# A change to a kernel

A Trainium2 kernel in raw Bass. Each change is traced through the code before it is run; then its result is given, and at the end why.

## The inputs

From the reference program:

~~~python
kernel_name = 'mk_vit_tower_postln_d1_tok_img1024_r4_bcb6dd'
~~~

The reference program's inputs, by name, type and shape:

~~~text
x: float32 [16, 3, 96, 96]
L0_tok_W: float32 [256, 768]
L0_tok_b: float32 [256]
L0_tok_cls_token: float32 [1, 1, 256]
L0_tok_pos_embedding: float32 [1, 37, 256]
L0_attn_ln1_g: float32 [256]
L0_attn_ln1_b: float32 [256]
L0_attn_ln2_g: float32 [256]
L0_attn_ln2_b: float32 [256]
L0_attn_q_U: float32 [256, 16, 48]
L0_attn_q_V: float32 [16, 48, 16]
L0_attn_q_b: float32 [16, 16]
L0_attn_k_U: float32 [256, 16, 48]
L0_attn_k_V: float32 [16, 48, 16]
L0_attn_k_b: float32 [16, 16]
L0_attn_v_U: float32 [256, 16, 48]
L0_attn_v_V: float32 [16, 48, 16]
L0_attn_v_b: float32 [16, 16]
L0_attn_out_U: float32 [256, 192]
L0_attn_out_V: float32 [192, 256]
L0_attn_out_b: float32 [256]
L0_attn_fc1_U: float32 [256, 128]
L0_attn_fc1_V: float32 [128, 1024]
L0_attn_fc1_b: float32 [1024]
L0_attn_fc2_U: float32 [1024, 128]
L0_attn_fc2_V: float32 [128, 256]
L0_attn_fc2_b: float32 [256]
L0_ffn_gate_w: float32 [15, 256]
L0_ffn_fc1_w: float32 [15, 512, 256]
L0_ffn_fc1_b: float32 [15, 512]
L0_ffn_geglu_mult: float32 [15, 256]
L0_ffn_fc2_w: float32 [15, 256, 256]
L0_ffn_fc2_b: float32 [15, 256]
L0_ffn_s_fc1_w: float32 [1024, 256]
L0_ffn_s_fc1_b: float32 [1024]
L0_ffn_s_geglu_mult: float32 [512]
L0_ffn_s_fc2_w: float32 [256, 512]
L0_ffn_s_fc2_b: float32 [256]
~~~

## The kernel

This version passes the check below. Parts that the changes do not touch are left out, as marked.

~~~python
from contextlib import ExitStack
import numpy as np
import concourse.bass as bass
from concourse import mybir
F32 = mybir.dt.float32
F32R = mybir.dt.float32r
BF16 = mybir.dt.bfloat16
ACT = mybir.ActivationFunctionType
ALU = mybir.AluOpType
AX = mybir.AxisListType
P = 128
B, CH, IMG, PATCH = 16, 3, 96, 16
NPATCH = (IMG // PATCH) ** 2
S = NPATCH + 1
T = B * S
NH = 2
HB = B // NH
HT = T // NH
HP = HB * NPATCH
D = 256
DC = D // P
KP = CH * PATCH * PATCH // P
H, DH, R = 16, 16, 48
HC = P // DH
R_OUT, RO = 192, 96
R_MLP = 128
FI = 4 * D
FIC = FI // P
E, TOPK, F, FS = 15, 3, 256, 512
NS = FS // F
NE = NS + E
W1C, W2C = DC * 2 * F, F // P * D
SMALL = 3 * (F // P)
EXP_COLS = W1C + W2C + SMALL
G3 = 3
NG = (H + G3 - 1) // G3
PAIRS = B // 2
QB = 64
QROWS = QB + S
PSLOT = (0, 1, 2, 4, 5, 3)
TT = 5
LAST = T - (TT - 1) * P
SQ = 32
NQ = P // SQ
QT = HT // NQ
TPAD = TT * P
EPS = 1e-5
OP_BANK = (0, 4)
HM_BANK, Z2_BANK, MO_BANK = 6, 4, 2
WARMS = 9
GATE_STEPS = 9
LOG_COLS = 20
_v = 0
def _col(n):
    global _v
    _v += n
    return _v - n
C_TOKB, C_POS, C_CLS = _col(DC), _col(DC * S), _col(DC)
C_LN1G, C_LN1B, C_LN2G, C_LN2B = _col(DC), _col(DC), _col(DC), _col(DC)
C_QB, C_KB, C_VB, C_OUTB = _col(DC), _col(DC), _col(DC), _col(DC)
C_FC1B, C_FC2B = _col(FIC), _col(DC)
NVEC = _v
_v = 0
C_ID, C_ONES, C_SEL, C_BLK, C_GRP, C_CAUS = _col(P), _col(P), _col(NQ * P), _col(HC), _col(DC * G3), _col(HC * S)
NCST = _v
def vit_tower_kernel(nc, patches, tok_w, vecs, csts, ut, vblk, out_u, out_v, fc1_u, fc1_v, fc2_u, fc2_v,
                     gate, experts, b2, out, comb_dram):
    ctx = ExitStack()
    with ctx:
        def sb(name, shape, dt=F32):
            return ctx.enter_context(nc.sbuf_tensor(name, shape, dt))
        def sem(name):
            return ctx.enter_context(nc.semaphore(name))
# ... lines 74 to 119 left out
        lg = sb("lg", [P, TT, LOG_COLS])
# ... lines 121 to 128 left out
        x_hi = sb("x_hi", [P, DC, T], F32R)
        x_lo = sb("x_lo", [P, DC, T], F32R)
        stage = sb("stage", [P, 2, EXP_COLS])
        small = sb("small", [P, 2, SMALL])
        w_hi = sb("w_hi", [P, 2, W1C + W2C], F32R)
        w_lo = sb("w_lo", [P, 2, W1C + W2C], F32R)
        cb = sb("cb", [P, 2, T])
        ones_t = sb("ones_t", [P, HT])
        t1 = sb("t1", [P, 2, HT])
        t2 = sb("t2", [P, 2, HT])
        a_hi = sb("a_hi", [P, 4, HT], F32R)
        a_lo = sb("a_lo", [P, 4, HT], F32R)
        at = 2 * 2 * DC * HC * S
# ... lines 142 to 145 left out
        gel = pt_mem[:, FIC * HT:(FIC + 2) * HT].rearrange("p (j t) -> p j t", j=2)
        z1 = tw_mem[:, 0:T].rearrange("p (n t) -> p n t", n=NH)
        z2 = tw_mem[:, T:2 * T].rearrange("p (n t) -> p n t", n=NH)
        ps = ctx.enter_context(nc.psum_tensor("ps", [P, 8, 512], F32))
# ... lines 150 to 154 left out
        ld_cb = [sem("ld_cb0"), sem("ld_cb1")]
# ... lines 156 to 168 left out
        z1_mm, z1_done, hm_mm, hm_done = sem("z1_mm"), sem("z1_done"), sem("hm_mm"), sem("hm_done")
        z2_mm, z2_done, mo_mm, mo_done = sem("z2_mm"), sem("z2_done"), sem("mo_mm"), sem("mo_done")
        lg_mm, gt, top_done = sem("lg_mm"), sem("gate_chain"), sem("top_done")
        gt_exp = sem("gate_exp")
        xs_hi, xs_lo = sem("xs_hi"), sem("xs_lo")
        w1_hi_done, w2_hi_done, w1_lo_done, w2_lo_done = sem("w1_hi"), sem("w2_hi"), sem("w1_lo"), sem("w2_lo")
        small_done = sem("small_done")
        g_mm, x_mm, gel_done, t1_done, t2_done = sem("g_mm"), sem("x_mm"), sem("gel_done"), sem("t1_done"), sem("t2_done")
        ah_done, al_done, y_mm = sem("ah_done"), sem("al_done"), sem("y_mm")
        y_done = sem("y_done")
        class Norm:
            def __init__(self, name, *banks):
                self.banks = banks
                self.mean, self.cen, self.sq = sem(name + "_mean"), sem(name + "_cen"), sem(name + "_sq")
                self.var, self.sd, self.rs = sem(name + "_var"), sem(name + "_sd"), sem(name + "_rs")
                self.bc, self.out, self.aff = sem(name + "_bc"), sem(name + "_out"), sem(name + "_aff")
        ln1, ln2, ln3, ln4 = Norm("ln1", 6, 7), Norm("ln2", 2, 3), Norm("ln3", 0, 1), Norm("ln4", 4, 5)
        VAR = 384
        def half(t, n):
            return t[:, :, n * HT:(n + 1) * HT]
        def mm(o, w, x, start=True, stop=True):
            return nc.tensor.matmul(o, w, x, start=start, stop=stop)
        def weight3(w, o, w_h, w_l, x_h, x_l, first, last):
            mm(o, w(w_h), x_h, start=first, stop=False)
            mm(o, w(w_h), x_l, start=False, stop=False)
            return mm(o, w(w_l), x_h, start=False, stop=last)
        def over_pairs(fori, turn):
            turn(0, 0, 3)
            with fori(0, 2) as i:
                turn(i * 2 + 1, 1, 3)
                turn(i * 2 + 2, 0, 3)
            turn(5, 1, 2)
            turn(6, 0, 1)
            turn(7, 1, 0)
        def keys_block(eng, p, par, u, c):
            return eng.tensor_tensor(
                kblk[:, par, u, c],
                kT[:, c, bass.ds(p * (2 * S) + u * S, S)].unsqueeze(1).to_broadcast([P, HC, S]),
                cst[:, C_BLK:C_BLK + HC].unsqueeze(2).to_broadcast([P, HC, S]), ALU.mult)
        def after(eng, semaphore, count):
            if not (isinstance(count, int) and count == 0):
                eng.wait_ge(semaphore, count)
        def over_experts(fori, expert):
            expert(0, 0, 0)
            expert(1, 1, 0)
            with fori(0, (NE - 3) // 2) as i:
                expert(i * 2 + 2, 0, i + 1)
                expert(i * 2 + 3, 1, i + 1)
            expert(NE - 1, 0, (NE - 1) // 2)
        PROJ_BANK = (4, 5, 6, 7, 0, 1, 4, 5, 6, 7, 4, 5)
        block = ctx.enter_context(nc.Block())
        @block.sync
        def _(sp):
            for k in range(KP):
                sp.dma_start(tw_sb[:, k], tok_w[:, k]).then_inc(ld_patch[k], 16)
                sp.dma_start(pt_sb[:, k], patches[:, k]).then_inc(ld_patch[k], 16)
            sp.dma_start(vec[:, :], vecs).then_inc(ld_vec, 16)
            sp.dma_start(cst[:, :], csts).then_inc(ld_cst, 16)
            for i in range(3):
                sp.dma_start(ut_sb[:, i], ut[:, i]).then_inc(ld_qkv[i], 16)
                sp.dma_start(vb_sb[:, i], vblk[:, i]).then_inc(ld_qkv[i], 16)
            sp.dma_start(ou_sb[:, :], out_u).then_inc(ld_out, 16)
# ... lines 231 to 237 left out
            def load_expert(e, par):
                if not (isinstance(e, int) and e < 2):
                    sp.wait_ge(small_done, e - 1)
                sp.dma_start(stage[:, par], experts[bass.ds(e * P, P), :]).then_inc(ld_exp[par], 16)
            for e in range(4):
                load_expert(e, e % 2)
            sp.wait_ge(gt, GATE_STEPS)
            for q in range(4):
                rows = comb_dram.rearrange("e (t q c) -> e t q c", q=4, c=32)[:, :, q, :]
                sp.dma_start(rows, combT[32 * q:32 * q + NE, :, :]).then_inc(st_comb, 16)
            sp.wait_ge(st_comb, 64)
            def load_weights(e, par):
                sp.wait_ge(t2_done, 4 * (e - 1))
                sp.dma_start(cb[:, par], comb_dram[bass.ds(e, 1), 0:T].to_broadcast([P, T])) \
                    .then_inc(ld_cb[par], 16)
            with sp.Fori(0, (NE - 5) // 2) as i:
                for par in range(2):
# ... lines 255 to 261 left out
            for n in range(NH):
                for c in range(DC):
                    sp.wait_ge(ln4.out, DC * n + c + 1)
                    sp.dma_start(out[c * P:(c + 1) * P, n * HT:(n + 1) * HT], sq[:, n, c]).then_inc(st_out, 16)
            sp.wait_ge(st_out, 16 * NH * DC)
        @block.gpsimd
        def _(pool):
            def stage_keys(p, par):
                if not (isinstance(p, int) and p < 2):
                    pool.wait_ge(s_mm, p - 1)
                for u, c in ((0, 0), (0, 1), (1, 0)):
                    keys_block(nc.gpsimd, p, par, u, c).then_inc(staged, 1)
            def stage_values(p, par):
                if isinstance(p, int):
                    pool.wait_ge(vt_done, 2 if p < PAIRS // 2 else 4)
                if not (isinstance(p, int) and p < 2):
                    pool.wait_ge(v_mm, p - 1)
                for c in range(DC):
                    for u in range(2):
                        pool.tensor_tensor(
                            vst[:, par, c, u].rearrange("p (r s) -> p r s", r=G3),
                            vT[:, c, bass.ds(p * (2 * S) + u * S, S)].unsqueeze(1).to_broadcast([P, G3, S]),
                            cst[:, C_GRP + c * G3:C_GRP + (c + 1) * G3].unsqueeze(2).to_broadcast([P, G3, S]),
                            ALU.mult).then_inc(v_staged, 1)
            pool.wait_ge(ld_cst, 16)
            pool.wait_ge(k_done, 2)
# ... lines 288 to 291 left out
            stage_keys(2, 0)
            def turn(p, par, ahead):
                if ahead >= 3:
                    stage_keys(p + 3, 1 - par)
                if ahead >= 2:
                    stage_values(p + 2, par)
                if isinstance(p, int) and p == 0:
                    pool.wait_ge(k_done, 4)
                    pool.wait_ge(vt_done, 4)
            over_pairs(pool.Fori, turn)
            for n in range(NH):
                pool.wait_ge(op_done, DC * (n + 1))
                pool.tensor_tensor(half(hs, n), half(h0, n), half(h1, n), ALU.add).then_inc(sum_done, 1)
            def split_lo(e, par, turn):
                pool.wait_ge(w1_hi_done, e + 1)
                if not (isinstance(e, int) and e < 2):
                    pool.wait_ge(x_mm, 4 * (e - 1))
                pool.tensor_tensor(w_lo[:, par, 0:W1C], stage[:, par, 0:W1C],
                                   w_hi[:, par, 0:W1C].bitcast(F32), ALU.subtract).then_inc(w1_lo_done, 1)
                pool.wait_ge(w2_hi_done, e + 1)
                if not (isinstance(e, int) and e < 2):
                    pool.wait_ge(y_mm, 4 * (e - 1))
                pool.tensor_tensor(w_lo[:, par, W1C:W1C + W2C], stage[:, par, W1C:W1C + W2C],
                                   w_hi[:, par, W1C:W1C + W2C].bitcast(F32), ALU.subtract).then_inc(w2_lo_done, 1)
                pool.tensor_copy(small[:, par], stage[:, par, W1C + W2C:EXP_COLS]).then_inc(small_done, 1)
            over_experts(pool.Fori, split_lo)
        @block.scalar
        def _(act):
            def squares(ln, n):
                act.wait_ge(ln.cen, n + 1)
                nc.scalar.activation(sq[:, n], xc[:, n], ACT.Square).then_inc(ln.sq, 1)
            def std(ln, n):
                act.wait_ge(ln.var, n + 1)
                nc.scalar.activation(sd[:, n], ps[:, ln.banks[n], VAR:VAR + QT], ACT.Sqrt,
                                     bias=eps_t[:, 0:1]).then_inc(ln.sd, 1)
            def warm(function):
                i = next(warms)
                nc.scalar.activation(warm_t[:, i:i + 1], eps_t[:, 0:1], function).then_inc(warmed, 1)
            warms = iter(range(WARMS))
            def affine_act(ln, n, gamma, beta):
                for c in range(DC):
                    act.wait_ge(ln.out, DC * n + c + 1)
                    nc.scalar.activation(xn[:, c, n * HT:(n + 1) * HT], sq[:, n, c], ACT.Identity,
                                         bias=vec[:, beta + c:beta + c + 1],
                                         scale=vec[:, gamma + c:gamma + c + 1]).then_inc(ln.aff, 1)
            def w1_hi(e, par, turn):
                act.wait_ge(ld_exp[par], 16 * (turn + 1))
                if not (isinstance(e, int) and e < 2):
                    act.wait_ge(x_mm, 4 * (e - 1))
                nc.scalar.activation(w_hi[:, par, 0:W1C], stage[:, par, 0:W1C], ACT.Copy).then_inc(w1_hi_done, 1)
            def w2_hi(e, par, turn):
                if not (isinstance(e, int) and e < 2):
                    act.wait_ge(y_mm, 4 * (e - 1))
                nc.scalar.activation(w_hi[:, par, W1C:W1C + W2C], stage[:, par, W1C:W1C + W2C],
                                     ACT.Copy).then_inc(w2_hi_done, 1)
            act.wait_ge(ld_vec, 16)
            act.wait_ge(init_done, 2)
            warm(ACT.Sqrt)
            squares(ln1, 0)
            squares(ln1, 1)
            std(ln1, 0)
            std(ln1, 1)
            for i in range(3):
                act.wait_ge(wt_mm, i + 1)
                nc.scalar.activation(wqkv[:, i].rearrange("p c d -> p (c d)"), ps[:, i, :], ACT.Copy) \
                    .then_inc(cmp_done, 1)
            affine_act(ln1, 0, C_LN1G, C_LN1B)
            affine_act(ln1, 1, C_LN1G, C_LN1B)
            def projection_out(n, dst, bias, done, first):
                for c in range(DC):
                    act.wait_ge(pr_mm, first + c + 1)
                    nc.scalar.activation(dst[:, c, n * HT:(n + 1) * HT], ps[:, PROJ_BANK[first + c], 0:HT],
                                         ACT.Identity, bias=vec[:, bias + c:bias + c + 1]).then_inc(done, 1)
            def stage_queries(p, par):
                if not (isinstance(p, int) and p < 2):
                    act.wait_ge(s_mm, p - 1)
                nc.scalar.activation(qst[:, par], qT[:, :, bass.ds(p * (2 * S), 2 * S)], ACT.Copy) \
                    .then_inc(q_staged, 1)
            def exps(p, par):
                act.wait_ge(s_cen, p + 1)
                if not (isinstance(p, int) and p < 2):
                    act.wait_ge(tr_mm, p - 1)
                    act.wait_ge(s_sum, p - 1)
                nc.scalar.activation(prob[0:QROWS, par], dsc[0:QROWS, par], ACT.Exp,
                                     scale=DH ** -0.5).then_inc(s_exp, 1)
            def context_out(p):
                act.wait_ge(ct_mm, p + 1)
                nc.scalar.activation(
                    cT[:, :, bass.ds(p * (2 * S), 2 * S)].rearrange("p c (u s) -> p c u s", u=2),
                    ps[:, 7, 256:256 + DC * P].rearrange("p (c u s) -> p c u s", c=DC, u=2)[:, :, :, 0:S],
                    ACT.Copy).then_inc(ct_done, 1)
# ... lines 383 to 394 left out
            act.wait_ge(q_done, 4)
            def turn(p, par, ahead):
                act.wait_ge(tr_mm, p + 1)
                after(act, pv_mm, p)
# ... lines 399 to 421 left out
            def mlp_gelu(g):
                f = g % FIC
                act.wait_ge(hm_mm, g + 1)
                nc.scalar.activation(hm[:, f], ps[:, HM_BANK + g % 2, 0:HT], ACT.Gelu_apprx_tanh,
                                     bias=vec[:, C_FC1B + f:C_FC1B + f + 1]).then_inc(hm_done, 1)
            for g in range(NH * FIC):
                mlp_gelu(g)
# ... lines 429 to 439 left out
                if g == 12:
                    squares(ln3, 0)
            warm(ACT.Sqrt)
            std(ln3, 0)
            def input_hi(n):
                for c in range(DC):
                    act.wait_ge(ln3.aff, DC * n + c + 1)
                    nc.scalar.activation(x_hi[:, c, n * HT:(n + 1) * HT], h3[:, c, n * HT:(n + 1) * HT],
                                         ACT.Copy).then_inc(xs_hi, 1)
            input_hi(0)
            squares(ln3, 1)
            std(ln3, 1)
            warm(ACT.Gelu)
            input_hi(1)
            def act_hi(k, u):
                act.wait_ge(t2_done, k + 1)
                if not (isinstance(k, int) and k < 4):
                    act.wait_ge(y_mm, k - 3)
                nc.scalar.activation(a_hi[:, u], t2[:, u % 2], ACT.Copy).then_inc(ah_done, 1)
            def expert(e, par, turn):
                for u in range(4):
                    k = e * 4 + u
                    j = u % 2
                    act.wait_ge(g_mm, k + 1)
                    if not (isinstance(k, int) and k < 2):
                        act.wait_ge(t1_done, k - 1)
                    if u == 0:
                        act.wait_ge(small_done, e + 1)
                    nc.scalar.activation(gel[:, u % 2], ps[:, 4 + 2 * (u % 2), 0:HT], ACT.Gelu,
                                         bias=small[:, par, j:j + 1]).then_inc(gel_done, 1)
                    if not (isinstance(k, int) and k == 0):
                        act_hi(k - 1, (u - 1) % 4)
                    if isinstance(k, int) and k == 3:
                        act.wait_ge(gt, 2)
                        nc.scalar.activation(lg[:, :, 0:E], lg[:, :, 0:E], ACT.Exp).then_inc(gt_exp, 1)
                        warm(ACT.Gelu)
                    more = not (isinstance(e, int) and (e == 0 or e == NE - 1))
                    if u == 0 and more:
                        w1_hi(e + 1, 1 - par, turn + par)
                    if u == 2 and more:
                        w2_hi(e + 1, 1 - par, turn + par)
            over_experts(act.Fori, expert)
            act_hi(4 * NE - 1, 3)
            warm(ACT.Sqrt)
            squares(ln4, 0)
            squares(ln4, 1)
            std(ln4, 0)
            std(ln4, 1)
        @block.vector
        def _(dve):
            nc.vector.memset(fill[:, :], 0.0).then_inc(fill_done, 1)
            nc.vector.memset(eps_t[:, :], EPS).then_inc(init_done, 1)
            nc.vector.memset(ones_t[:, :], 1.0).then_inc(init_done, 1)
            nc.vector.memset(comb[:, :, :], 1.0).then_inc(init_done, 1)
            nc.vector.memset(lg[:, :, :], -1.0).then_inc(init_done, 1)
            dve.wait_ge(ld_cst, 16)
            nc.vector.tensor_copy(ident_bf[:, :], cst[:, C_ID:C_ID + S]).then_inc(init_done, 1)
# ... lines 497 to 499 left out
            for c in range(DC):
                hv = h0[:, c, :].rearrange("p (b s) -> p b s", b=B)
                nc.vector.tensor_scalar(hv[:, :, 0], pos[:, c, 0:1].to_broadcast([P, B]),
                                        vec[:, C_CLS + c:C_CLS + c + 1], None, ALU.add).then_inc(emb_done, 1)
            for n in range(NH):
                for c in range(DC):
                    dve.wait_ge(emb_mm, 2 * n + c + 1)
                    hv = h0[:, c, :].rearrange("p (b s) -> p b s", b=B)
                    nc.vector.scalar_tensor_tensor(
# ... lines 509 to 511 left out
                        pos[:, c, 1:S].unsqueeze(1).to_broadcast([P, HB, NPATCH]),
                        ALU.add, ALU.add).then_inc(emb_done, 1)
            def centre(ln, n, src):
                dve.wait_ge(ln.mean, n + 1)
                nc.vector.tensor_tensor(
                    xc[:, n], half(src, n),
                    ps[:, ln.banks[n], 0:HT].unsqueeze(1).to_broadcast([P, DC, HT]),
                    ALU.subtract).then_inc(ln.cen, 1)
            def inverse_std(ln, n):
                dve.wait_ge(ln.sd, n + 1)
                nc.vector.reciprocal(rs[:, n], sd[:, n]).then_inc(ln.rs, 1)
            def scale(ln, n):
                dve.wait_ge(ln.bc, n + 1)
                for c in range(DC):
                    nc.vector.tensor_tensor(sq[:, n, c], xc[:, n, c], ps[:, ln.banks[n], 0:HT],
                                            ALU.mult).then_inc(ln.out, 1)
            centre(ln1, 0, h0)
            centre(ln1, 1, h0)
# ... lines 530 to 536 left out
            def keys_out(n):
                for c in range(DC):
                    g = 6 * n + 2 + c
                    dve.wait_ge(pr_mm, g + 1)
                    nc.vector.tensor_scalar(kT[:, c, n * HT:(n + 1) * HT], ps[:, PROJ_BANK[g], 0:HT],
                                            vec[:, C_KB + c:C_KB + c + 1], None, ALU.add).then_inc(k_done, 1)
            def by_head(par):
                return ps[0:QROWS, 2 * par:2 * par + 2, 0:HC * S].rearrange("p c (h s) -> p c h s", h=HC)
            def maxima(p, par):
                dve.wait_ge(s_mm, p + 1)
                nc.vector.tensor_reduce(mx[0:QROWS, par].rearrange("p (c h) -> p c h", c=DC), by_head(par),
                                        AX.X, ALU.max).then_inc(s_max, 1)
            def centred(p, par):
                if not (isinstance(p, int) and p < 2):
                    dve.wait_ge(s_exp, p - 1)
                dve.wait_ge(s_max, p + 1)
                nc.vector.tensor_tensor(
                    dsc[0:QROWS, par].rearrange("p (c h) s -> p c h s", c=DC), by_head(par),
                    mx[0:QROWS, par].rearrange("p (c h) -> p c h", c=DC).unsqueeze(3)
                    .to_broadcast([QROWS, DC, HC, S]), ALU.subtract).then_inc(s_cen, 1)
            def sums(p, par):
                dve.wait_ge(s_exp, p + 1)
                nc.vector.tensor_reduce(sm[0:QROWS, par], prob[0:QROWS, par], AX.X, ALU.add).then_inc(s_sum, 1)
                dve.wait_ge(s_sum, p + 1)
                nc.vector.reciprocal(rsm[0:QROWS, par], sm[0:QROWS, par]).then_inc(s_rec, 1)
            def key_block(p, par):
                if not (isinstance(p, int) and p < 2):
                    dve.wait_ge(s_mm, p - 1)
                keys_block(nc.vector, p, par, 1, 1).then_inc(k11_staged, 1)
# ... lines 566 to 576 left out
            def attention_out(n):
                for c in range(DC):
                    dve.wait_ge(op_mm, 2 * n + c + 1)
                    nc.vector.scalar_tensor_tensor(
                        h1[:, c, n * HT:(n + 1) * HT], ps[:, OP_BANK[n] + c, 0:HT],
                        vec[:, C_OUTB + c:C_OUTB + c + 1],
                        h0[:, c, n * HT:(n + 1) * HT], ALU.add, ALU.add).then_inc(op_done, 1)
            def turn(p, par, ahead):
                if ahead >= 3:
                    key_block(p + 3, 1 - par)
# ... lines 587 to 593 left out
                nc.vector.tensor_tensor(
                    cx[0:QROWS], ps[0:QROWS, 7, 0:D].rearrange("p (h d) -> p h d", h=H),
                    rsm[0:QROWS, par].unsqueeze(2).to_broadcast([QROWS, H, DH]), ALU.mult).then_inc(cx_done, 1)
                if ahead >= 2:
                    centred(p + 2, par)
# ... lines 599 to 606 left out
            def mlp_out(n):
                for c in range(DC):
                    dve.wait_ge(mo_mm, 2 * n + c + 1)
                    nc.vector.scalar_tensor_tensor(
                        hs[:, c, n * HT:(n + 1) * HT], ps[:, MO_BANK + c, 0:HT], vec[:, C_FC2B + c:C_FC2B + c + 1],
                        hs[:, c, n * HT:(n + 1) * HT], ALU.add, ALU.add).then_inc(mo_done, 1)
            def z1_out(n):
                dve.wait_ge(z1_mm, n + 1)
                nc.vector.tensor_copy(z1[:, n], ps[:, n, 0:HT]).then_inc(z1_done, 1)
            def z2_out(n):
                dve.wait_ge(z2_mm, n + 1)
                nc.vector.tensor_copy(z2[:, n], ps[:, Z2_BANK + n, 0:HT]).then_inc(z2_done, 1)
# ... lines 619 to 623 left out
            z2_out(0)
            dve.wait_ge(sum_done, NH)
            mlp_out(0)
            centre(ln3, 0, hs)
# ... lines 628 to 630 left out
            def scale_h3(n):
                dve.wait_ge(ln3.bc, n + 1)
                for c in range(DC):
                    nc.vector.tensor_tensor(h3[:, c, n * HT:(n + 1) * HT], xc[:, n, c], ps[:, ln3.banks[n], 0:HT],
                                            ALU.mult).then_inc(ln3.aff, 1)
            def input_lo(n):
                for c in range(DC):
                    dve.wait_ge(xs_hi, DC * n + c + 1)
                    nc.vector.tensor_tensor(x_lo[:, c, n * HT:(n + 1) * HT], h3[:, c, n * HT:(n + 1) * HT],
                                            x_hi[:, c, n * HT:(n + 1) * HT].bitcast(F32),
                                            ALU.subtract).then_inc(xs_lo, 1)
            scale_h3(0)
            centre(ln3, 1, hs)
            input_lo(0)
            inverse_std(ln3, 1)
            scale_h3(1)
            input_lo(1)
            def link(ins):
                ins.then_inc(gt, 1)
            def softmax_start():
                dve.wait_ge(lg_mm, 1)
                lps = ps[:, 3, 0:TT * 16].rearrange("p (t e) -> p t e", t=TT)[:, :, 0:E]
                link(nc.vector.tensor_reduce(g1[:, :], lps, AX.X, ALU.max))
                dve.wait_ge(gt, 1)
                link(nc.vector.tensor_tensor(lg[:, :, 0:E], lps, g1[:, :].unsqueeze(2).to_broadcast([P, TT, E]),
                                             ALU.subtract))
            def softmax_end():
                dve.wait_ge(gt_exp, 1)
                link(nc.vector.tensor_reduce(g1[:, :], lg[:, :, 0:E], AX.X, ALU.add))
                dve.wait_ge(gt, 3)
                link(nc.vector.reciprocal(g2[:, :], g1[:, :]))
                dve.wait_ge(gt, 4)
                link(nc.vector.tensor_tensor(lg[:, :, 0:E], lg[:, :, 0:E],
                                             g2[:, :].unsqueeze(2).to_broadcast([P, TT, E]), ALU.mult))
                dve.wait_ge(gt, 5)
                for t in range(TT):
                    nc.vector.max(top[:, t], lg[:, t]).then_inc(top_done, 1)
            def select():
                dve.wait_ge(top_done, TT)
                nc.vector.memset(top[:, :, TOPK:8], -1.0).then_inc(top_done, 1)
                link(nc.vector.tensor_reduce(g1[:, :], top[:, :, 0:TOPK], AX.X, ALU.add))
                dve.wait_ge(top_done, TT + 1)
                for t in range(TT):
                    nc.vector.match_replace(rep[:, t], top[:, t], lg[:, t], 0.0).then_inc(top_done, 1)
            def renorm():
                dve.wait_ge(gt, 6)
                nc.vector.tensor_scalar(g2[:, :], g1[:, :], 1e-20, None, ALU.add).then_inc(top_done, 1)
                dve.wait_ge(top_done, 2 * TT + 2)
                link(nc.vector.reciprocal(g1[:, :], g2[:, :]))
                nc.vector.tensor_tensor(rep[:, :, 0:E], lg[:, :, 0:E], rep[:, :, 0:E], ALU.subtract) \
                    .then_inc(top_done, 1)
                dve.wait_ge(gt, 7)
                dve.wait_ge(top_done, 2 * TT + 3)
                link(nc.vector.tensor_tensor(comb[:, :, NS:NE], rep[:, :, 0:E],
                                             g1[:, :].unsqueeze(2).to_broadcast([P, TT, E]), ALU.mult))
                dve.wait_ge(gt, 8)
                link(nc.vector.transpose(combT[:, :, :].rearrange("p t c -> p (t c)"),
                                         comb[:, :, :].rearrange("p t c -> p (t c)")))
            routing = {2: softmax_start, 3: softmax_end, 4: select, 5: renorm}
            def act_lo(k, u):
                dve.wait_ge(ah_done, k + 1)
                nc.vector.tensor_tensor(a_lo[:, u], t2[:, u % 2], a_hi[:, u].bitcast(F32),
                                        ALU.subtract).then_inc(al_done, 1)
            def expert(e, par, turn):
                for u in range(4):
                    k = e * 4 + u
                    n, j = u // 2, u % 2
                    dve.wait_ge(x_mm, k + 1)
                    dve.wait_ge(gel_done, k + 1)
                    if u == 0:
                        dve.wait_ge(small_done, e + 1)
                    nc.vector.scalar_tensor_tensor(
                        t1[:, j], ps[:, 5 + 2 * j, 0:HT], small[:, par, 2 + j:3 + j], gel[:, j],
                        ALU.add, ALU.mult).then_inc(t1_done, 1)
                    if not (isinstance(k, int) and k == 0):
                        act_lo(k - 1, (u - 1) % 4)
                    dve.wait_ge(t1_done, k + 1)
                    if isinstance(e, int) and e < 2:
                        weight = ones_t[:, :]
                    else:
                        if u == 0:
                            dve.wait_ge(ld_cb[par], 16 * turn)
                        weight = cb[:, par, n * HT:(n + 1) * HT]
                    if not (isinstance(k, int) and k < 2):
                        dve.wait_ge(al_done, k - 1)
                    nc.vector.scalar_tensor_tensor(
                        t2[:, j], t1[:, j], small[:, par, 4 + j:5 + j], weight,
                        ALU.mult, ALU.mult).then_inc(t2_done, 1)
                    if isinstance(k, int) and k in routing:
                        routing[k]()
                    if isinstance(k, int) and k == 4 * NE - 1:
                        add_input(0)
            def add_input(n):
                dve.wait_ge(y_mm, 4 * (NE - 1) + 2 * n + 2)
                for c in range(DC):
                    nc.vector.tensor_tensor(hs[:, c, n * HT:(n + 1) * HT], ps[:, 2 * n + c, 0:HT],
                                            h3[:, c, n * HT:(n + 1) * HT], ALU.add).then_inc(y_done, 1)
            over_experts(dve.Fori, expert)
            act_lo(4 * NE - 1, 3)
            add_input(1)
            centre(ln4, 0, hs)
            centre(ln4, 1, hs)
            inverse_std(ln4, 0)
            inverse_std(ln4, 1)
            scale(ln4, 0)
            scale(ln4, 1)
        @block.tensor
        def _(pe):
            def keep_clock(bank, count):
                for _ in range(count):
                    mm(ps[:, bank, 0:HT], fill[:, 0:P], fill[:, :])
            def mean(ln, n, src, made, count):
                for c in range(DC):
                    pe.wait_ge(made, count - DC + c + 1)
                    last = mm(ps[:, ln.banks[n], 0:HT], ones_d, src[:, c, n * HT:(n + 1) * HT], c == 0, c == DC - 1)
                last.then_inc(ln.mean, 1)
            def var(ln, n):
                pe.wait_ge(ln.sq, n + 1)
                for c in range(DC):
                    for q in range(NQ):
                        last = mm(ps[SQ * q:SQ * (q + 1), ln.banks[n], VAR:VAR + QT], ones_d[:, 0:SQ],
                                  sq[:, n, c, q * QT:(q + 1) * QT], c == 0, c == DC - 1)
                last.then_inc(ln.var, 1)
            def spread(ln, n):
                pe.wait_ge(ln.rs, n + 1)
                for q in range(NQ):
                    last = mm(ps[:, ln.banks[n], q * QT:(q + 1) * QT], cst[:, C_SEL + q * P:C_SEL + (q + 1) * P],
                              rs[:, n])
                last.then_inc(ln.bc, 1)
            def compose(i):
                pe.wait_ge(ld_qkv[i], 32)
                pe.wait_ge(emb_done, 3 + i)
                for c in range(DC):
                    for j in range(4):
                        last = mm(ps[32 * j:32 * (j + 1), i, c * D:(c + 1) * D],
                                  vb_sb[:, i, 4 * c + j], ut_sb[:, i, 4 * c + j])
                last.then_inc(cmp_mm, 1)
            def weight_transposed(i):
                pe.wait_ge(wt_out, i + 1)
                for k in range(DC):
                    for c in range(DC):
                        last = nc.tensor.transpose(ps[:, i, k * D + c * P:k * D + (c + 1) * P],
                                                   wT[:, i, c, k * P:(k + 1) * P], ident)
                last.then_inc(wt_mm, 1)
# ... lines 775 to 825 left out
            def context_transposed(p):
                pe.wait_ge(cx_done, p + 1)
                for c in range(DC):
                    last = nc.tensor.transpose(ps[:, 7, 256 + c * P:256 + c * P + QROWS],
                                               cx[0:QROWS, c * HC:(c + 1) * HC].rearrange("p h d -> p (h d)"),
                                               cst[0:QROWS, C_ID:C_ID + QROWS])
                last.then_inc(ct_mm, 1)
# ... lines 833 to 854 left out
            def output_projection(n, c):
                for k in range(DC):
                    last = mm(ps[:, OP_BANK[n] + c, 0:HT], wo[:, k, c * P:(c + 1) * P],
                              cT[:, k, n * HT:(n + 1) * HT], k == 0, k == DC - 1)
                last.then_inc(op_mm, 1)
            def turn(p, par, ahead):
                pe.wait_ge(s_exp, p + 1)
                after(pe, tr_done, p * 2)
# ... lines 863 to 906 left out
            def first_low(n):
                pe.wait_ge(ln2.aff, DC * (n + 1))
                for k in range(DC):
                    last = mm(ps[:, n, 0:HT], f1u[:, k], xn[:, k, n * HT:(n + 1) * HT], k == 0, k == DC - 1)
                last.then_inc(z1_mm, 1)
            def hidden(g):
                n, f = g // FIC, g % FIC
                pe.wait_ge(z1_done, n + 1)
                if g >= 2:
                    pe.wait_ge(hm_done, g - 1)
                mm(ps[:, HM_BANK + g % 2, 0:HT], f1v[:, f * P:(f + 1) * P], z1[:, n]).then_inc(hm_mm, 1)
            def second_low(g):
                n, f = g // FIC, g % FIC
                pe.wait_ge(hm_done, g + 1)
                ins = mm(ps[:, Z2_BANK + n, 0:HT], f2u[:, f], hm[:, f], f == 0, f == FIC - 1)
                if f == FIC - 1:
                    ins.then_inc(z2_mm, 1)
            def mlp_out(n):
                pe.wait_ge(z2_done, n + 1)
                if n:
                    pe.wait_ge(mo_done, 2)
                for c in range(DC):
                    mm(ps[:, MO_BANK + c, 0:HT], f2v[:, c * P:(c + 1) * P], z2[:, n]).then_inc(mo_mm, 1)
# ... lines 930 to 953 left out
            mlp_out(1)
            spread(ln3, 0)
            mean(ln3, 1, hs, mo_done, 4)
            keep_clock(3, 4)
            def logits():
                pe.wait_ge(ln3.aff, NH * DC)
                pe.wait_ge(ld_gate, 16)
                pe.wait_ge(init_done, 6)
                for t in range(TT):
                    rows = P if t < TT - 1 else LAST
                    for k in range(DC):
                        last = mm(ps[0:rows, 3, 16 * t:16 * t + E], h3[:, k, t * P:t * P + rows], gw[:, k], k == 0, k == DC - 1)
                last.then_inc(lg_mm, 1)
            def down(k, u, par, first=False, last_one=False):
                n, j = u // 2, u % 2
                pe.wait_ge(al_done, k + 1)
                for c in range(DC):
                    last = weight3(lambda w: w[:, par, W1C + j * D + c * P:W1C + j * D + (c + 1) * P],
                                   ps[:, 2 * n + c, 0:HT], w_hi, w_lo, a_hi[:, u], a_lo[:, u],
                                   first, last_one)
                last.then_inc(y_mm, 1)
            def expert(e, par, turn):
                for u in range(4):
                    k = e * 4 + u
                    n, j = u // 2, u % 2
                    if u == 0:
                        pe.wait_ge(w1_lo_done, e + 1)
                        pe.wait_ge(w2_lo_done, e + 1)
                    if isinstance(k, int) and k == 1:
                        pe.wait_ge(hm_done, NH * FIC)
                    if isinstance(k, int) and k == 4:
                        pe.wait_ge(gt, 2)
                    if not (isinstance(k, int) and k < 2):
                        pe.wait_ge(t1_done, k - 1)
                    for which, done in ((1, g_mm), (0, x_mm)):
                        for c in range(DC):
                            at = c * 2 * F + which * F + j * P
                            if isinstance(e, int) and e == 0 and j == 0 and which:
                                pe.wait_ge(xs_lo, DC * n + c + 1)
                            last = weight3(lambda w: w[:, par, at:at + P],
                                           ps[:, 4 + 2 * j + (1 - which), 0:HT], w_hi, w_lo,
                                           x_hi[:, c, n * HT:(n + 1) * HT], x_lo[:, c, n * HT:(n + 1) * HT],
                                           c == 0, c == DC - 1)
                        last.then_inc(done, 1)
                        if isinstance(k, int) and k == 1 and which:
                            spread(ln3, 1)
                    if isinstance(k, int) and k == 0:
                        var(ln3, 1)
                    if isinstance(k, int) and k == 1:
                        keep_clock(3, 8)
                    if isinstance(k, int) and k == 2:
                        logits()
                    if isinstance(k, int) and k == 4 * (NE - 1):
                        second_biases()
                    if u >= 2:
                        down(k - 2, u - 2, par, first=isinstance(e, int) and e == 0 and u == 2,
                             last_one=isinstance(e, int) and e == NE - 1 and u == 3)
                    elif not (isinstance(e, int) and e == 0):
                        down(k - 2, u + 2, 1 - par, first=isinstance(e, int) and e == 1 and u == 0)
            def second_biases():
                pe.wait_ge(ld_b2, 16)
                pe.wait_ge(ld_c17, 16)
                for n in range(NH):
                    for c in range(DC):
                        mm(ps[:, 2 * n + c, 0:HT], b2_sb[:, c * P:(c + 1) * P],
                           comb17[:, n * HT:(n + 1) * HT], False, False)
            over_experts(pe.Fori, expert)
            down(4 * NE - 2, 2, (NE - 1) % 2)
            down(4 * NE - 1, 3, (NE - 1) % 2, last_one=True)
            mean(ln4, 0, hs, y_done, 2)
            mean(ln4, 1, hs, y_done, 4)
            var(ln4, 0)
            var(ln4, 1)
            spread(ln4, 0)
            spread(ln4, 1)
def _features(a):
    a = np.asarray(a)
    a = np.moveaxis(a, -1, 0)
    a = a.reshape((a.shape[0] // P, P) + a.shape[1:])
    return np.ascontiguousarray(np.moveaxis(a, 0, 1))
def kernel(**inputs):
    import concourse.bacc as bacc
    from concourse.bass_utils import run_bass_kernel_spmd as run
    a = {k.replace("L0_", ""): np.asarray(v) for k, v in inputs.items()}
# ... lines 1038 to 1050 left out
    arrays["csts"] = np.concatenate([
        np.eye(P), np.full((P, P), 1.0 / D), np.repeat(p == SQ * np.arange(NQ)[None, :], P, axis=1), (p // DH == np.arange(HC)[None, :]),
        ((np.arange(DC)[None, :, None] * HC + p[:, :, None] // DH) % G3 == np.arange(G3)).reshape(P, DC * G3),
        np.where(np.tile(np.arange(S), HC)[None, :] > p, -1e9, 0.0)], axis=1).astype(f32)
# ... lines 1055 to 1077 left out
    mult = np.concatenate([a["ffn_s_geglu_mult"].reshape(NS, F), a["ffn_geglu_mult"]])
# ... lines 1079 to 1089 left out
    args = [nc.dram_tensor(k, v.shape, F32, kind="ExternalInput").ap() for k, v in arrays.items()]
    out = nc.dram_tensor("out", (D, T), F32, kind="ExternalOutput").ap()
    comb_dram = nc.dram_tensor("comb_dram", (NE, TPAD), F32, kind="Internal").ap()
# ... lines 1093 to 1096 left out
~~~

## The check

Each version is built for the chip and then run in the instruction-level simulator with its race detector on. The run must end, and the outputs must be finite and agree with the reference within bounds. A version can fail by a data race, a semaphore race, a deadlock, NaN or inf, wrong values, a read of memory that it has not written, or a refusal by the build. The simulator fills memory that was never written with NaN and refuses most reads of bytes that still belong to an earlier tile. The race detector takes semaphore waits and drains, with what follows from them, as order. Queue order serves between TensorE's matmuls and transposes, except in the row-tile case below; on another engine it does not order a compute instruction's write after an earlier compute instruction's read, whatever the distance. It also counts as data races, when nothing orders them, two engines on one PSUM bank and 32-partition quadrant, reads included; two matmuls from different row tiles of one tiling mode into one bank and quadrant; and two Pool instructions in which different Q7 cores both read or both write the same 16 partitions, the cores being counted from each operand's start partition. A wait on an engine's compute instruction covers its earlier compute instructions. Most reads of SBUF or PSUM bytes last written under another tensor's name are refused, padding included.

## Change 1, to the kernel above

~~~diff
--- before.py
+++ after.py
@@ -215,6 +215,18 @@
                 expert(i * 2 + 2, 0, i + 1)
                 expert(i * 2 + 3, 1, i + 1)
             expert(NE - 1, 0, (NE - 1) // 2)
+        def over_units(fori, unit):
+            for k in range(8):
+                unit(k, k % 4, k // 2 % 2, k // 2 % 2, 0, k // 4, k in (0, 2))
+            def expert(e, par, turn):
+                for u in range(4):
+                    unit(e * 4 + u, u, e, par, turn, u // 2, u == 0)
+            with fori(0, (NE - 3) // 2) as i:
+                expert(i * 2 + 2, 0, i + 1)
+                expert(i * 2 + 3, 1, i + 1)
+            expert(NE - 1, 0, (NE - 1) // 2)
+        def is_unit(k, count):
+            return isinstance(k, int) and k == count
         PROJ_BANK = (4, 5, 6, 7, 0, 1, 4, 5, 6, 7, 4, 5)
         block = ctx.enter_context(nc.Block())
         @block.sync
@@ -337,11 +349,11 @@
             def w1_hi(e, par, turn):
                 act.wait_ge(ld_exp[par], 16 * (turn + 1))
                 if not (isinstance(e, int) and e < 2):
-                    act.wait_ge(x_mm, 4 * (e - 1))
+                    act.wait_ge(x_mm, 6 if isinstance(e, int) and e == 2 else 4 * (e - 1))
                 nc.scalar.activation(w_hi[:, par, 0:W1C], stage[:, par, 0:W1C], ACT.Copy).then_inc(w1_hi_done, 1)
             def w2_hi(e, par, turn):
                 if not (isinstance(e, int) and e < 2):
-                    act.wait_ge(y_mm, 4 * (e - 1))
+                    act.wait_ge(y_mm, 6 if isinstance(e, int) and e == 2 else 4 * (e - 1))
                 nc.scalar.activation(w_hi[:, par, W1C:W1C + W2C], stage[:, par, W1C:W1C + W2C],
                                      ACT.Copy).then_inc(w2_hi_done, 1)
             act.wait_ge(ld_vec, 16)
@@ -450,35 +462,38 @@
             squares(ln3, 1)
             std(ln3, 1)
             warm(ACT.Gelu)
-            input_hi(1)
             def act_hi(k, u):
                 act.wait_ge(t2_done, k + 1)
                 if not (isinstance(k, int) and k < 4):
                     act.wait_ge(y_mm, k - 3)
                 nc.scalar.activation(a_hi[:, u], t2[:, u % 2], ACT.Copy).then_inc(ah_done, 1)
-            def expert(e, par, turn):
-                for u in range(4):
-                    k = e * 4 + u
-                    j = u % 2
-                    act.wait_ge(g_mm, k + 1)
-                    if not (isinstance(k, int) and k < 2):
-                        act.wait_ge(t1_done, k - 1)
+            def unit(k, u, e, par, turn, n, first):
+                j = u % 2
+                act.wait_ge(g_mm, k + 1)
+                if not (isinstance(k, int) and k < 2):
+                    act.wait_ge(t1_done, k - 1)
+                if first:
+                    act.wait_ge(small_done, e + 1)
+                nc.scalar.activation(gel[:, j], ps[:, 4 + 2 * j, 0:HT], ACT.Gelu,
+                                     bias=small[:, par, j:j + 1]).then_inc(gel_done, 1)
+                if not is_unit(k, 0):
+                    act_hi(k - 1, (u - 1) % 4)
+                if is_unit(k, 1):
+                    input_hi(1)
+                if is_unit(k, 3):
+                    act.wait_ge(gt, 2)
+                    nc.scalar.activation(lg[:, :, 0:E], lg[:, :, 0:E], ACT.Exp).then_inc(gt_exp, 1)
+                    warm(ACT.Gelu)
+                if is_unit(k, 6):
+                    w1_hi(2, 0, 1)
+                if is_unit(k, 7):
+                    w2_hi(2, 0, 1)
+                if not (isinstance(k, int)):
                     if u == 0:
-                        act.wait_ge(small_done, e + 1)
-                    nc.scalar.activation(gel[:, u % 2], ps[:, 4 + 2 * (u % 2), 0:HT], ACT.Gelu,
-                                         bias=small[:, par, j:j + 1]).then_inc(gel_done, 1)
-                    if not (isinstance(k, int) and k == 0):
-                        act_hi(k - 1, (u - 1) % 4)
-                    if isinstance(k, int) and k == 3:
-                        act.wait_ge(gt, 2)
-                        nc.scalar.activation(lg[:, :, 0:E], lg[:, :, 0:E], ACT.Exp).then_inc(gt_exp, 1)
-                        warm(ACT.Gelu)
-                    more = not (isinstance(e, int) and (e == 0 or e == NE - 1))
-                    if u == 0 and more:
                         w1_hi(e + 1, 1 - par, turn + par)
-                    if u == 2 and more:
+                    if u == 2:
                         w2_hi(e + 1, 1 - par, turn + par)
-            over_experts(act.Fori, expert)
+            over_units(act.Fori, unit)
             act_hi(4 * NE - 1, 3)
             warm(ACT.Sqrt)
             squares(ln4, 0)
@@ -644,7 +659,6 @@
             input_lo(0)
             inverse_std(ln3, 1)
             scale_h3(1)
-            input_lo(1)
             def link(ins):
                 ins.then_inc(gt, 1)
             def softmax_start():
@@ -691,41 +705,41 @@
                 dve.wait_ge(ah_done, k + 1)
                 nc.vector.tensor_tensor(a_lo[:, u], t2[:, u % 2], a_hi[:, u].bitcast(F32),
                                         ALU.subtract).then_inc(al_done, 1)
-            def expert(e, par, turn):
-                for u in range(4):
-                    k = e * 4 + u
-                    n, j = u // 2, u % 2
-                    dve.wait_ge(x_mm, k + 1)
-                    dve.wait_ge(gel_done, k + 1)
-                    if u == 0:
-                        dve.wait_ge(small_done, e + 1)
-                    nc.vector.scalar_tensor_tensor(
-                        t1[:, j], ps[:, 5 + 2 * j, 0:HT], small[:, par, 2 + j:3 + j], gel[:, j],
-                        ALU.add, ALU.mult).then_inc(t1_done, 1)
-                    if not (isinstance(k, int) and k == 0):
-                        act_lo(k - 1, (u - 1) % 4)
-                    dve.wait_ge(t1_done, k + 1)
-                    if isinstance(e, int) and e < 2:
-                        weight = ones_t[:, :]
-                    else:
-                        if u == 0:
-                            dve.wait_ge(ld_cb[par], 16 * turn)
-                        weight = cb[:, par, n * HT:(n + 1) * HT]
-                    if not (isinstance(k, int) and k < 2):
-                        dve.wait_ge(al_done, k - 1)
-                    nc.vector.scalar_tensor_tensor(
-                        t2[:, j], t1[:, j], small[:, par, 4 + j:5 + j], weight,
-                        ALU.mult, ALU.mult).then_inc(t2_done, 1)
-                    if isinstance(k, int) and k in routing:
-                        routing[k]()
-                    if isinstance(k, int) and k == 4 * NE - 1:
-                        add_input(0)
+            def unit(k, u, e, par, turn, n, first):
+                j = u % 2
+                dve.wait_ge(x_mm, k + 1)
+                dve.wait_ge(gel_done, k + 1)
+                if first:
+                    dve.wait_ge(small_done, e + 1)
+                nc.vector.scalar_tensor_tensor(
+                    t1[:, j], ps[:, 5 + 2 * j, 0:HT], small[:, par, 2 + j:3 + j], gel[:, j],
+                    ALU.add, ALU.mult).then_inc(t1_done, 1)
+                if not is_unit(k, 0):
+                    act_lo(k - 1, (u - 1) % 4)
+                dve.wait_ge(t1_done, k + 1)
+                if isinstance(k, int) and k < 8:
+                    weight = ones_t[:, :]
+                else:
+                    if first:
+                        dve.wait_ge(ld_cb[par], 16 * turn)
+                    weight = cb[:, par, n * HT:(n + 1) * HT]
+                if not (isinstance(k, int) and k < 2):
+                    dve.wait_ge(al_done, k - 1)
+                nc.vector.scalar_tensor_tensor(
+                    t2[:, j], t1[:, j], small[:, par, 4 + j:5 + j], weight,
+                    ALU.mult, ALU.mult).then_inc(t2_done, 1)
+                if is_unit(k, 1):
+                    input_lo(1)
+                if isinstance(k, int) and k in routing:
+                    routing[k]()
+                if is_unit(k, 4 * NE - 1):
+                    add_input(0)
             def add_input(n):
                 dve.wait_ge(y_mm, 4 * (NE - 1) + 2 * n + 2)
                 for c in range(DC):
                     nc.vector.tensor_tensor(hs[:, c, n * HT:(n + 1) * HT], ps[:, 2 * n + c, 0:HT],
                                             h3[:, c, n * HT:(n + 1) * HT], ALU.add).then_inc(y_done, 1)
-            over_experts(dve.Fori, expert)
+            over_units(dve.Fori, unit)
             act_lo(4 * NE - 1, 3)
             add_input(1)
             centre(ln4, 0, hs)
@@ -964,52 +978,54 @@
                     for k in range(DC):
                         last = mm(ps[0:rows, 3, 16 * t:16 * t + E], h3[:, k, t * P:t * P + rows], gw[:, k], k == 0, k == DC - 1)
                 last.then_inc(lg_mm, 1)
-            def down(k, u, par, first=False, last_one=False):
-                n, j = u // 2, u % 2
+            def down(k, u, par, n, first=False, last_one=False):
+                j = u % 2
                 pe.wait_ge(al_done, k + 1)
                 for c in range(DC):
                     last = weight3(lambda w: w[:, par, W1C + j * D + c * P:W1C + j * D + (c + 1) * P],
                                    ps[:, 2 * n + c, 0:HT], w_hi, w_lo, a_hi[:, u], a_lo[:, u],
                                    first, last_one)
                 last.then_inc(y_mm, 1)
-            def expert(e, par, turn):
-                for u in range(4):
-                    k = e * 4 + u
-                    n, j = u // 2, u % 2
-                    if u == 0:
-                        pe.wait_ge(w1_lo_done, e + 1)
+            def unit(k, u, e, par, turn, n, first):
+                j = u % 2
+                if first:
+                    pe.wait_ge(w1_lo_done, e + 1)
+                if is_unit(k, 1):
+                    pe.wait_ge(hm_done, NH * FIC)
+                if is_unit(k, 6):
+                    pe.wait_ge(gt, 2)
+                if not (isinstance(k, int) and k < 2):
+                    pe.wait_ge(t1_done, k - 1)
+                for which, done in ((1, g_mm), (0, x_mm)):
+                    for c in range(DC):
+                        at_c = c * 2 * F + which * F + j * P
+                        if (is_unit(k, 0) or is_unit(k, 4)) and which:
+                            pe.wait_ge(xs_lo, DC * n + c + 1)
+                        last = weight3(lambda w: w[:, par, at_c:at_c + P],
+                                       ps[:, 4 + 2 * j + (1 - which), 0:HT], w_hi, w_lo,
+                                       x_hi[:, c, n * HT:(n + 1) * HT], x_lo[:, c, n * HT:(n + 1) * HT],
+                                       c == 0, c == DC - 1)
+                    last.then_inc(done, 1)
+                    if is_unit(k, 1) and which:
+                        spread(ln3, 1)
+                if is_unit(k, 0):
+                    var(ln3, 1)
+                if is_unit(k, 2):
+                    logits()
+                if is_unit(k, 4 * (NE - 1)):
+                    second_biases()
+                if isinstance(k, int) and k < 2:
+                    return
+                if isinstance(k, int) and k < 8:
+                    if k in (2, 4):
+                        pe.wait_ge(w2_lo_done, k // 2)
+                    down(k - 2, (u + 2) % 4, (k - 2) // 2 % 2, (k - 2) // 4, first=k in (2, 6))
+                elif u < 2:
+                    down(k - 2, u + 2, 1 - par, 1)
+                else:
+                    if u == 2:
                         pe.wait_ge(w2_lo_done, e + 1)
-                    if isinstance(k, int) and k == 1:
-                        pe.wait_ge(hm_done, NH * FIC)
-                    if isinstance(k, int) and k == 4:
-                        pe.wait_ge(gt, 2)
-                    if not (isinstance(k, int) and k < 2):
-                        pe.wait_ge(t1_done, k - 1)
-                    for which, done in ((1, g_mm), (0, x_mm)):
-                        for c in range(DC):
-                            at = c * 2 * F + which * F + j * P
-                            if isinstance(e, int) and e == 0 and j == 0 and which:
-                                pe.wait_ge(xs_lo, DC * n + c + 1)
-                            last = weight3(lambda w: w[:, par, at:at + P],
-                                           ps[:, 4 + 2 * j + (1 - which), 0:HT], w_hi, w_lo,
-                                           x_hi[:, c, n * HT:(n + 1) * HT], x_lo[:, c, n * HT:(n + 1) * HT],
-                                           c == 0, c == DC - 1)
-                        last.then_inc(done, 1)
-                        if isinstance(k, int) and k == 1 and which:
-                            spread(ln3, 1)
-                    if isinstance(k, int) and k == 0:
-                        var(ln3, 1)
-                    if isinstance(k, int) and k == 1:
-                        keep_clock(3, 8)
-                    if isinstance(k, int) and k == 2:
-                        logits()
-                    if isinstance(k, int) and k == 4 * (NE - 1):
-                        second_biases()
-                    if u >= 2:
-                        down(k - 2, u - 2, par, first=isinstance(e, int) and e == 0 and u == 2,
-                             last_one=isinstance(e, int) and e == NE - 1 and u == 3)
-                    elif not (isinstance(e, int) and e == 0):
-                        down(k - 2, u + 2, 1 - par, first=isinstance(e, int) and e == 1 and u == 0)
+                    down(k - 2, u - 2, par, 0, last_one=is_unit(k, 4 * NE - 1))
             def second_biases():
                 pe.wait_ge(ld_b2, 16)
                 pe.wait_ge(ld_c17, 16)
@@ -1017,9 +1033,9 @@
                     for c in range(DC):
                         mm(ps[:, 2 * n + c, 0:HT], b2_sb[:, c * P:(c + 1) * P],
                            comb17[:, n * HT:(n + 1) * HT], False, False)
-            over_experts(pe.Fori, expert)
-            down(4 * NE - 2, 2, (NE - 1) % 2)
-            down(4 * NE - 1, 3, (NE - 1) % 2, last_one=True)
+            over_units(pe.Fori, unit)
+            down(4 * NE - 2, 2, (NE - 1) % 2, 1)
+            down(4 * NE - 1, 3, (NE - 1) % 2, 1, last_one=True)
             mean(ln4, 0, hs, y_done, 2)
             mean(ln4, 1, hs, y_done, 4)
             var(ln4, 0)
~~~

### Trace

1. Hunks in order.
 - `over_units`, `is_unit`: units 0..7 become (expert 0,1 on half 0, then 0,1 on half 1); the Fori covers experts 2..15, then 16.
 - ACT `w1_hi`, `w2_hi`: for e == 2 the waits become `x_mm` 6 and `y_mm` 6.
 - ACT units: `input_hi(1)` moves into unit 1, and `w1_hi(2)`, `w2_hi(2)` go to units 6, 7. Touches x_hi, w_hi, gel, a_hi.
 - DVE: `input_lo(1)` moves into unit 1; the ones weight is used for k < 8. Touches x_lo, t1, t2, cb.
 - PE: `down` takes n; the `gt` wait moves to unit 6, `xs_lo` waits sit at units 0 and 4, the `w2_lo_done` wait moves, `keep_clock(3, 8)` goes. Banks 0-3 (y) and 4-7 (g, x).
 - PE tail: the last two `down` calls pass n = 1.

2. Schedule by hand, as (k: u,e,par,n,first): 0: 0,0,0,0,T; 1: 1,0,0,0,F; 2: 2,1,1,0,T; 3: 3,1,1,0,F; 4: 0,0,0,1,F; 5: 1,0,0,1,F; 6: 2,1,1,1,F; 7: 3,1,1,1,F. All eight (expert, half, j) combinations occur once, with j = u%2 = k%2. NE is 17, so the Fori makes 7 trips: e = 2..15, k = 8..63. Then e = 16 gives k = 64..67. Each unit is covered once.

3. Do the `down` calls match these units? Unit k calls `down(k - 2, (u + 2) % 4, (k - 2) // 2 % 2, (k - 2) // 4, first=k in (2, 6))`.
 - k=2: down(0, slot 0, par 0, n 0, start); k=3: down(1, slot 1, par 0, n 0); k=4: down(2, slot 2, par 1, n 0); k=5: down(3, slot 3, par 1, n 0).
 - k=6: down(4, slot 0, par 0, n 1, start); k=7: down(5, slot 1, par 0, n 1).
 - k=8 (e=2, par 0): `down(k - 2, u + 2, 1 - par, 1)` = down(6, slot 2, par 1, n 1); k=9: down(7, slot 3, par 1, n 1); k=10: down(8, slot 0, par 0, n 0).
 Slot is always k%4, as in `act_hi(k - 1, (u - 1) % 4)`. One start falls on banks 0,1 and one on banks 2,3, each on its first down. The PSUM page of the Trainium skill says a `first_mm` clears the bits of the whole bank, so a second start would lose sums; none exists. In the tail k=67 gives down(65, n 0, last_one), then 66 and 67 with n 1.

4. Start-up across engines, since `input_hi(1)` moved: is there a cycle? ACT `std(ln3, 1)` needs var from PE unit 0, whose matmuls need only `xs_lo` 2 from `input_lo(0)`. DVE `inverse_std(ln3, 1)` follows, then `scale_h3(1)` needs `bc` 2 from `spread(ln3, 1)` in PE unit 1, after that unit's g matmuls. These wait only `hm_done` 16. ACT unit 0 needs `g_mm` 1 and `small_done` 1. ACT unit 1: gelu, `act_hi(0)` (t2_done 1, from DVE unit 0), then `input_hi(1)` with `ln3.aff` 3, 4, already given by `scale_h3(1)`. DVE unit 1: `act_lo(0)`, t2, then `input_lo(1)` waits `xs_hi` 3, 4. No edge runs backwards.

5. Who writes x_hi and x_lo half 1 before PE reads them? Units 0..3 read n = 0 only. Unit 4 waits `xs_lo` DC*1+c+1 = 3, 4 while `which` is 1. The x_hi write is covered through `dve.wait_ge(xs_hi, DC * n + c + 1)`. Units 5..7 come later on the PE queue. `input_hi(0)` and `input_lo(0)` stay before unit 0.

6. Weights for expert 1 are now needed at unit 2. It waits `w1_lo_done` 2. The Pool's `split_lo(1)` skips the x_mm and y_mm waits for e < 2 and needs `w1_hi_done` 2 and `w2_hi_done` 2. The old ACT units first issued `w1_hi(2)`, in unit 4 of expert 1, so experts 0 and 1 were cast before the units; those lines are left out. down(0) waits `w2_lo_done` 1; down(2) at k=4 waits 2; down(8) at unit 10 waits 3.

7. Reuse of w slot 0 by expert 2. Its last W1 readers are units 4, 5, so `x_mm` 6 is the right count; its last W2 readers are down(4), down(5), so `y_mm` 6. Pool `split_lo` still waits `x_mm` 4*(2-1) = 4 before writing w_lo slot 0. Does that race with units 4, 5? Pool also waits `w1_hi_done` 3, signalled by `w1_hi(2)`, which itself waited `x_mm` 6. Likewise `w2_hi_done` 3 carries `y_mm` 6. Order that follows from waits counts, so the weak count does no harm.

8. `small[:, 0]` is overwritten by Pool after `w2_hi_done` 3. y_mm 6 needs al_done 6, hence DVE t2 of unit 5 and the ACT gelu of unit 5. For expert 3: `x_mm` 8 and `y_mm` 8 cover units 2, 3, 6, 7. `ld_exp[0]` for `w1_hi(2, 0, 1)` is 32, two loads; in the Fori e=2 calls w1_hi(3, 1, 1+0), again 32. At e=15, turn 7 + par 1 = 8 gives `ld_exp[0]` 144, nine loads for experts 0,2,..,16.

9. Could ACT stall at units 6, 7? `w1_hi(2)` needs x_mm 6, and g_mm 7 was already seen. `w2_hi(2)` needs y_mm 6: down(5) in PE unit 7, after al_done 6 from DVE unit 6, after ACT `act_hi(5)` in unit 6. Met. ACT unit 8 waits small_done 3, which needs only w2_hi(2). PE unit 8 waits w1_lo_done 3. ACT unit 10 `w2_hi(3)` needs y_mm 8 from PE unit 9, whose al_done 8 is DVE unit 8's `act_lo(7)`, before the `ld_cb` wait.

10. Slots. a_hi: act_hi(4) waits `y_mm` 1, down(0), same slot; downs stay in numeric order. t2[j] waits al_done k-1. gel[j] waits t1_done k-1, and so do the PE's banks 4+2j and 5+2j. cb: units 8.. wait 16*turn, and load_weights for e=4 waits t2_done 12, after expert 2's units 8..11.

11. Bank 3. The logits of unit 2 write it, and `softmax_start` reads it in DVE unit 2. The first y write there is down(4) in unit 6, after `gt` 2, which covers both reads. Units 4 and 5 write banks 0, 1 only. Bank 1 was read by `scale_h3(1)`; logits' `ln3.aff` 4 precedes down(0).
 Removing `keep_clock(3, 8)`: logits for t=4 write 80 rows, while DVE reads all 128 in columns 64:79. What lies in rows 80..127? `keep_clock(3, 4)` after `mean(ln3, 1, ...)` still writes zeros over columns 0:296 of bank 3, and nothing else writes that bank before unit 2. Those bytes are written and finite.

12. Removed waits: ACT reaches unit 0 without `ln3.aff` 4, DVE without `xs_hi` 4. Unit 0 touches gel, t1, t2, and bank 4/5 data under `g_mm`, `x_mm`. Earlier DVE work up to `input_lo(0)` is covered by xs_lo through g_mm. The remaining DVE pair touches sd, rs, xc, h3, bank 1, none written by unit 0 on ACT or DVE. The placement of h3 is in lines left out.

13. Routing: units 2..5 still run the gate chain. ACT unit 3 waits gt 2 and gives `gt_exp`. gt reaches 9 in unit 5, before cb is needed at unit 8. `add_input(0)` at k=67 waits y_mm 66, down(65), met in PE unit 67.

14. Weighing: no step left a fault open. The riskiest new access is Pool's write of w_lo slot 0 behind a count of only 4, closed by `pool.wait_ge(w1_hi_done, e + 1)` with ACT's `x_mm` 6 behind it. The next is x_lo half 1, closed by `pe.wait_ge(xs_lo, DC * n + c + 1)` at unit 4. The forecast is a pass.

Verdict before the run: it passes the check (chance of passing: 90 in 100).

### Result

The version passed the check.

## Why change 1 passed

A near version deadlocked:

~~~text
DeadlockException: Deadlock detected!
simulate(): machine quiescent with 46 timeline(s) still parked — deadlock:
  core 0 I-1048: parked on SemWait { wait: SyncWait { sync_type: semaphore, id: 208, ant_name: Some("ln3_bc"), wait_mode: sem_ge_imm, wait_value: Some(2), wait_reg: None }, receive_overhead_ns: 7 }
  core 0 I-2010: parked on SemWait { wait: SyncWait { sync_type: semaphore, id: 178, ant_name: Some("t1_done"), wait_mode: sem_ge_imm, wait_value: Some(1), wait_reg: None }, receive_overhead_ns: 29 }
[cut]
~~~

From that version to this one:

~~~diff
--- before.py
+++ after.py
@@ -48,5 +48,4 @@
 OP_BANK = (0, 4)
 HM_BANK, Z2_BANK, MO_BANK = 6, 4, 2
-SPREAD_UNIT = 2
 WARMS = 9
 GATE_STEPS = 9
@@ -464,5 +463,4 @@
             std(ln3, 1)
             warm(ACT.Gelu)
-            input_hi(1)
             def act_hi(k, u):
                 act.wait_ge(t2_done, k + 1)
@@ -481,4 +479,6 @@
                 if not is_unit(k, 0):
                     act_hi(k - 1, (u - 1) % 4)
+                if is_unit(k, 1):
+                    input_hi(1)
                 if is_unit(k, 3):
                     act.wait_ge(gt, 2)
@@ -660,5 +660,4 @@
             inverse_std(ln3, 1)
             scale_h3(1)
-            input_lo(1)
             def link(ins):
                 ins.then_inc(gt, 1)
@@ -730,4 +729,6 @@
                     t2[:, j], t1[:, j], small[:, par, 4 + j:5 + j], weight,
                     ALU.mult, ALU.mult).then_inc(t2_done, 1)
+                if is_unit(k, 1):
+                    input_lo(1)
                 if isinstance(k, int) and k in routing:
                     routing[k]()
@@ -1006,5 +1007,5 @@
                                        c == 0, c == DC - 1)
                     last.then_inc(done, 1)
-                    if is_unit(k, SPREAD_UNIT) and which:
+                    if is_unit(k, 1) and which:
                         spread(ln3, 1)
                 if is_unit(k, 0):
~~~

The start-up of half 1 is where it could most easily have broken. On DVE, `scale_h3(1)` stands before `over_units(dve.Fori, unit)` and waits `ln3.bc` 2. The first `t1_done` comes only after it. The PE gives `ln3.bc` 2 in `spread(ln3, 1)`, placed inside a unit by `if is_unit(k, 1) and which:`. Unit 1 is the last unit that skips `pe.wait_ge(t1_done, k - 1)`, because of `k < 2`.

In the near version `SPREAD_UNIT = 2` put the spread behind unit 2's wait for `t1_done` 1. The message shows both ends: I-1048 parked on `ln3_bc` 2, which must be DVE, and I-2010 parked on `t1_done` 1, likely the PE's unit 2. ACT would still be held at `input_hi(1)`, whose `ln3.aff` 3 is given by `scale_h3(1)` itself.

Moving `input_hi(1)` and `input_lo(1)` into unit 1 does not by itself break this cycle, since `scale_h3(1)` stays in front of the units (not run separately). The rule comes from the code's waits and in-order queues, and the message agrees: a signal must not sit behind a wait that its own waiter can satisfy only after it has that signal.

On a chip. No chip run of this version is shown, and a pass in the simulator leaves that open.

The trace in hindsight. The forecast was right. Step 4 decided it: it follows var, std, `inverse_std(ln3, 1)`, `spread(ln3, 1)` and `scale_h3(1)`, and says of unit 1's g matmuls "These wait only `hm_done` 16", which is 2 * 8 and leaves no `t1_done` wait. Step 4's "need only `xs_lo` 2" leaves out that PE unit 0 also waits `w1_lo_done` 1, which the Pool gives without waiting on this chain. The final step names Pool's w_lo write as riskiest and leaves out how close the spread stands to unit 2's wait. Step 6 infers the early casts of experts 0 and 1 from left-out lines, and step 12 leaves the placement of h3 unseen. The pass settles in the simulator the doubts about the weak `x_mm` 4 count, the rows 80..127 of bank 3, and those left-out lines.

To carry over. When a reordered software pipeline keeps a start-up signal inside a numbered unit, check which unit first waits for something that the consumer engine gives only after it has that signal, and that the signal is issued before that wait.
